# A change to a kernel

A Trainium2 kernel in raw Bass. Each change is traced through the code before it is run; then its result is given, and at the end why.

## The inputs

From the reference program:

~~~python
kernel_name = 'mk_gnn_preln_d2_gnn_r8_c8ffa0'
~~~

The reference program's inputs, by name, type and shape:

~~~text
x: float32 [12500, 256]
src: int32 [200000]
dst: int32 [200000]
edge_attr_64: float32 [200000, 64]
L0_gnn_W1: float32 [256, 256]
L0_gnn_al1: float32 [4, 64]
L0_gnn_ar1: float32 [4, 64]
L0_gnn_W2: float32 [256, 256]
L0_gnn_al2: float32 [4, 64]
L0_gnn_ar2: float32 [4, 64]
L1_gnn_W1: float32 [64, 256]
L1_gnn_b1: float32 [256]
L1_gnn_W2: float32 [256, 256]
L1_gnn_b2: float32 [256]
L1_gnn_U1: float32 [512, 256]
L1_gnn_c1: float32 [256]
L1_gnn_U2: float32 [256, 256]
L1_gnn_c2: float32 [256]
~~~

## The kernel

This version passes the check below. Parts that the changes do not touch are left out, as marked.

~~~python
from contextlib import ExitStack
import concourse.bass as bass
from concourse import mybir
P = 128
F = 256
H = 4
D = F // H
HW = D + 1
ROW = H * HW
NR = 64
U = 16
R = H * U
G4 = 4
# ... lines 14 to 31 left out
class LoopLinked:
    def __init__(self, eng, sem, turn, per):
        self.eng, self.sem, self.turn, self.per, self.n = eng, sem, turn, per, 0
    def run(self, ins):
# ... lines 36 to 38 left out
        self.eng.wait_ge(self.sem, self.turn * self.per + self.n)
# ... lines 40 to 73 left out
def constants(nc, K):
    with ExitStack() as ctx:
# ... lines 76 to 86 left out
        def _(dve):
# ... lines 88 to 91 left out
            link.run(dve.tensor_scalar(K.ident[:, :], K.col[:, :], K.row[:, 0:1], None, ALU.is_equal))
            dve.tensor_copy(K.ident_r[:, :], K.ident[:, :])
# ... lines 94 to 104 left out
            link.run(dve.tensor_copy(K.col3[:, :], K.ident[0:3, 0:3]))
            link.run(dve.memset(K.eps[:, :], EPS))
def pad_edges(nc, S, K, M, src, dst, attr):
    EB, E = S.EB, S.E
    tail = EB * P - E
    with ExitStack() as ctx:
# ... lines 111 to 114 left out
        ahead = sb("ahead", [P, EB], I32)
# ... lines 116 to 130 left out
        def _(sp):
# ... lines 132 to 138 left out
            sp.dma_start(ahead[:, :], M.dst_all[1:EB * P + 1].rearrange("(p c) -> p c", p=P)).then_inc(loaded, 16)
# ... lines 140 to 148 left out
        def _(dve):
# ... lines 150 to 152 left out
            link.run(dve.tensor_tensor(falls[:, :], ahead[:, :], here[:, :], ALU.is_lt))
# ... lines 154 to 156 left out
def sort_edges(nc, S, K, M, attr):
    EB, E = S.EB, S.E
    with ExitStack() as ctx:
# ... lines 160 to 176 left out
        before = sb("before", [P, P])
# ... lines 178 to 187 left out
        passed = sem("passed")
        block = phase_block(nc, ctx, sem)
        def where_unsorted(eng, name, body):
# ... lines 191 to 194 left out
            eng.sem_inc(passed, 1)
        @block.sync
        def _(sp):
            def body():
# ... lines 199 to 211 left out
                with sp.Fori(0, EB) as c:
# ... lines 213 to 215 left out
                    sp.sem_inc(which_free, 1)
            where_unsorted(sp, "sp", body)
        @block.gpsimd
        def _(pool):
            def body():
                pool.iota(number[:, :], [[1, EB]], base=0, channel_multiplier=EB).then_inc(numbered, 1)
                for d in range(2):
                    with pool.Fori(0, EB) as c:
                        hold(pool, sent_up[d], c + 1, passed)
# ... lines 225 to 227 left out
                        pool.sem_inc(sent_free[d], 1)
                with pool.Fori(0, EB) as c:
                    hold(pool, which_up, c + 1, passed)
                    pool.indirect_dma_start(moved[:, :], None, attr, bass.IndirectOffsetOnAxis(which[:, :], 0)).then_inc(gathered, 16)
                    pool.wait_ge(gathered, c * 16 + 16)
                    pool.sem_inc(moved_up, 1)
# ... lines 234 to 246 left out
        def _(dve):
            def body():
# ... lines 249 to 256 left out
                for d in range(2):
# ... lines 258 to 268 left out
                    dve.sem_inc(counts_up[d], 1)
# ... lines 270 to 273 left out
                    dve.sem_inc(sent_free[d], 1)
# ... lines 275 to 289 left out
                dve.sem_inc(which_free, 1)
# ... lines 291 to 294 left out
def visit_tables(nc, S, K, M):
    EB, V, NC, NT, E = S.EB, S.V, S.NC, S.NT, S.E
    W = EB + 1
    CH = 512
    with ExitStack() as ctx:
# ... lines 300 to 331 left out
        turned = ps("turned", [P, 2, 512])
# ... lines 333 to 367 left out
        def _(pe):
# ... lines 369 to 375 left out
            for n, (which, c, w) in enumerate(turns):
                if n >= 2:
                    pe.wait_ge(kept, n - 1)
                for k in range(w):
                    mm = pe.transpose(turned[:, n % 2, k * P:k * P + P], (src_f if which else local)[:, c + k, :], K.ident[:, :])
                mm.then_inc(turned_up, 1)
# ... lines 382 to 390 left out
        def _(act):
            for n, (which, c, w) in enumerate(turns):
                act.wait_ge(turned_up, n + 1)
                out = (src_t if which else local_t)[:, c * P:(c + w) * P]
                act.activation(out, turned[:, n % 2, 0:w * P], ACT.Copy).then_inc(kept, 1)
        @block.vector
        def _(dve):
# ... lines 398 to 405 left out
            link.run(dve.memset(until[:, :], -1.0))
            link.run(dve.memset(skip[:, :], 0.0))
            link.run(dve.scalar_tensor_tensor(junk[0:1, 0:EB], tiles[:, 1, :], 1.0, tiles[:, 0, :], ALU.add, ALU.subtract))
            link.run(dve.tensor_tensor_scan(until[:, 1:W], one[:, 1:W], junk[0:1, 0:EB], 0.0, ALU.mult, ALU.add))
            link.run(dve.tensor_copy(skip[:, 0:1], tiles[:, 0, 0:1]))
            if EB > 1:
                link.run(dve.scalar_tensor_tensor(skip[:, 1:EB], tiles[:, 0, 1:EB], -1.0, tiles[:, 1, 0:EB - 1],
                                                  ALU.add, ALU.subtract))
            dve.sem_inc(rows_up, 1)
            for n, (a, w) in enumerate(chunks * 2):
                dve.wait_ge(edges_in, n + 1)
                out = until_b if n < len(chunks) else skip_b
                dve.tensor_copy(out[:, a:a + w], bcast[:, n % 2, 0:w]).then_inc(broad, 1)
            dve.wait_ge(broad, 2 * len(chunks))
            dve.sem_inc(lists, 1)
            for c in range(NC):
                link.run(dve.scalar_tensor_tensor(junk[:, :], until_b[:, :], number[:, c:c + 1], ones_b[:, :],
                                                  ALU.is_le, ALU.mult, accum_out=count[:, c:c + 1]))
                link.run(dve.scalar_tensor_tensor(junk[:, :], until_b[:, :], number[:, c:c + 1], skip_b[:, :],
                                                  ALU.is_le, ALU.mult, accum_out=tile_v[:, c:c + 1]))
            link.run(dve.tensor_scalar(block_f[:, :], count[:, :], -1.0, EB - 1.0, ALU.add, ALU.min))
            dve.tensor_copy(block_i[:, :], block_f[:, :]).then_inc(lists, 1)
            link.run(dve.tensor_tensor(tile_v[:, :], tile_v[:, :], number[:, :], ALU.add))
            link.run(dve.tensor_scalar(tile_c[:, :], tile_v[:, :], NT - 1.0, None, ALU.min))
            link.run(dve.tensor_scalar(tile_m[:, :], tile_v[:, :], -float(P), None, ALU.mult))
            dve.tensor_copy(tile_i[:, :], tile_c[:, :]).then_inc(lists, 1)
            dve.wait_ge(got, 2 * NC * 16)
            dve.tensor_copy(dst_f[:, :, :], rows_d[:, :, :]).then_inc(local_up, 1)
            link.run(dve.tensor_copy(src_f[:, :, :], rows_s[:, :, :]))
            dve.wait_ge(local_up, 1)
            link.run(dve.tensor_tensor(local[:, :, :], dst_f[:, :, :], tile_m[:, :].unsqueeze(2).broadcast_to([P, NC, P]), ALU.add))
            dve.tensor_copy(local_h[:, :, :], local[:, :, :]).then_inc(local_up, 2)
            dve.wait_ge(prevs, 16)
            link.run(dve.tensor_tensor(same[:, :, :], dst_f[:, :, :], prev_f[:, :, :], ALU.is_equal))
            link.run(dve.tensor_copy(same0[:, :], same[:, :, 0]))
            link.run(dve.tensor_scalar(same[:, :, :], same[:, :, :], -1.0, BIG, ALU.add, ALU.mult))
            dve.tensor_reduce(alike[:, :], same[:, :, 1:P], AX.X, ALU.min)
            dve.tensor_reduce(whole[:, :], same[:, :, :], AX.X, ALU.min).then_inc(cols, 1)
def attention_weights(nc, K, M, W_dram, al, ar, Waug, layer):
    with ExitStack() as ctx:
        sb, ps, sem = allocators(nc, ctx, f"weights{layer}")
        w = sb("w", [P, 2, F])
        a = sb("a", [P, 2, F])
        prod = sb("prod", [P, 2, 2, F])
        loaded, linked = sem("w_loaded"), sem("dve_linked")
        block = phase_block(nc, ctx, sem)
        @block.sync
        def _(sp):
            sp.dma_start(w[:, :, :], W_dram.rearrange("(k p) f -> p k f", p=P)).then_inc(loaded, 16)
            for n, v in enumerate((al, ar)):
                row = v.rearrange("(o h) d -> o (h d)", o=1)
                sp.dma_start(a[:, n, :], row.broadcast_to([P, F])).then_inc(loaded, 16)
        @block.vector
        def _(dve):
            link = Linked(dve, linked)
            dve.wait_ge(loaded, 48)
            for k in range(2):
                row = Waug[:, k, 0:ROW].rearrange("p (h d) -> p h d", d=HW)
                dve.tensor_copy(row[:, :, 0:D], w[:, k, :].rearrange("p (h d) -> p h d", d=D))
                for n in range(2):
                    link.run(dve.tensor_tensor(prod[:, k, n, :], w[:, k, :], a[:, n, :], ALU.mult))
                    out = row[:, :, D] if n == 0 else Waug[:, k, ROW:ROW + H]
                    link.run(dve.tensor_reduce(out, prod[:, k, n, :].rearrange("p (h d) -> p h d", d=D), AX.X, ALU.add))
class Nodes:
    def __init__(self, S):
        self.S, self.turns = S, (S.NT - 2) // (2 * G4)
        self.last = (S.NT - 2, 2 * self.turns, 0, 2, S.LAST)
    def at(self, j, k):
        return j * (2 * G4) + k * G4, j * 2 + k, k % 2, G4, P
    def run(self, eng, group):
        with eng.Fori(0, self.turns) as j:
            for k in range(2):
# ... lines 478 to 499 stand in the diff
    eng.sem_inc(passed, 1)
def half(g, p):
    return g // 2 if isinstance(g, int) else (g - p) // 2
def tiles_of(table, tile, n):
    return table[bass.ds(tile * P, n * P), :].rearrange("(k p) f -> p k f", p=P)
def load_tiles(eng, buf, p, table, tile, n, rows, done):
    eng.dma_start(buf[:, p, 0:n - 1, :], tiles_of(table, tile, n - 1)).then_inc(done, 16)
    eng.dma_start(buf[0:rows, p, n - 1, :], table[bass.ds((tile + n - 1) * P, rows), :]).then_inc(done, 16)
def by_tile_and_head(acc, tile, n):
    return acc[:, bass.ds(tile * ROW, n * ROW)].rearrange("p (k h d) -> p k h d", h=H, d=HW)
def project_nodes(nc, S, K, M, first, x, Waug, er3, acc):
    NT = S.NT
    nodes = Nodes(S)
    with ExitStack() as ctx:
        sb, ps, sem = allocators(nc, ctx, "project1" if first else "project2")
        xin = sb("xin", [P, 2, G4, F]) if first else None
        stats = sb("stats", [P, 2, G4, nc.vector.BN_STATS_DIM])
        mv = sb("mv", [P, 2, G4, 2])
        den = sb("den", [P, 2, G4, H])
        dev = sb("dev", [P, 2, G4])
        scale = sb("scale", [P, 2, G4])
        shift = sb("shift", [P, 2, G4])
        low = sb("low", [P, 2, G4, F])
        h = sb("h", [P, 2, G4, F])
        hT = sb("hT", [P, 2, G4, F])
        row = sb("row", [P, 2, G4, ROW])
        er = sb("er", [P, NT, H])
        rest = sb("rest", [P, NT, H])
        psT = ps("psT", [P, 2, 512])
        psF = ps("psF", [P, G4, 512])
        (used, moments, devs, scales, h_up, low_up, exp_up, turned, hT_up, products, kept, h_free, row_free,
         linked, cleared) = (sem(n) for n in (
             "x_used", "moments", "devs", "scales", "h_up", "low_up", "exp_up", "turned", "hT_up",
             "products", "rows_kept", "h_free", "row_free", "dve_linked", "cleared"))
        split, passed = sem("split"), sem("passed")
        loaded = [sem("loaded0"), sem("loaded1")]
        h_stored, row_stored = ([sem.lasting(f"{n}_stored{p}") for p in range(2)] for n in ("h", "row"))
        TURNED = 2 * G4
        block = phase_block(nc, ctx, sem)
        @block.sync
        def _(sp):
            def group(tile, g, p, n, rows):
                sp.wait_ge(used, g + 1)
                if rows != P:
                    sp.wait_ge(cleared, 1)
                load_tiles(sp, xin, p, x, tile, n, rows, loaded[p])
            if first:
                nodes.run(sp, group)
        @block.gpsimd
        def _(pool):
            def output(tile, g, p, n, rows):
                if not first:
                    hold(pool, h_up, g + 1, passed)
                    pool.dma_start(tiles_of(M.h2, tile, n), h[:, p, 0:n, :]).then_inc(h_stored[p], 16)
                    pool.wait_ge(h_stored[p], half(g, p) * 16 + 16)
                    pool.sem_inc(h_free, 1)
            def table(tile, g, p, n, rows):
                hold(pool, kept, tile + n + G4, passed)
                pool.dma_start(tiles_of(M.table, tile, n), row[:, p, 0:n, :]).then_inc(row_stored[p], 16)
                pool.wait_ge(row_stored[p], half(g, p) * 16 + 16)
                pool.sem_inc(row_free, 1)
            nodes.skewed(pool, [output, table])
        @block.tensor
        def _(pe):
            def product(T, p, k):
                pe.wait_ge(hT_up, T + 3)
                pe.wait_ge(kept, T + 1)
                for c in range(2):
# ... lines 568 to 584 stand in the diff
            act.sem_inc(hT_up, 2)
            if first:
                act.sem_inc(used, 2)
            def front(tile, g, p, n, rows):
                if first:
                    act.wait_ge(moments, g + 1)
                    act.activation(dev[:, p, 0:n], mv[:, p, 0:n, 1], ACT.Sqrt, bias=K.eps[:, 0:1]).then_inc(devs, 1)
                    act.wait_ge(scales, g + 1)
                    act.wait_ge(turned, tile + (TURNED - G4))
# ... lines 594 to 599 stand in the diff
                    act.wait_ge(low_up, g + 1)
                    act.activation(low[:, p, 0:n, :], low[:, p, 0:n, :], ACT.Exp).then_inc(exp_up, 1)
            def back(tile, g, p, n, rows):
# ... lines 603 to 608 stand in the diff
            dve.sem_inc(kept, G4)
            dve.sem_inc(turned, TURNED)
            dve.sem_inc(h_free, 2)
            dve.sem_inc(row_free, 2)
            per = 2 if first else 3
            def normal(tile, g, p, n, rows):
                link = LoopLinked(dve, linked, g, per)
                if rows != P:
                    dve.wait_ge(used, g + 1)
                    dve.memset(xin[:, p, n - 1, :], 0.0).then_inc(cleared, 1)
                dve.wait_ge(loaded[p], half(g, p) * 32 + 32)
                for k in range(n):
                    ins = dve.bn_stats(stats[:, p, k, :], xin[:, p, k, :])
                link.run(ins)
                dve.sem_inc(passed, 1)
                for k in range(n):
                    ins = dve.bn_aggr(mv[:, p, k, :], stats[:, p, k, :])
                ins.then_inc(moments, 1)
                dve.wait_ge(devs, g + 1)
                dve.wait_ge(moments, g + 1)
                link.run(dve.reciprocal(scale[:, p, 0:n], dev[:, p, 0:n]))
                dve.scalar_tensor_tensor(shift[:, p, 0:n], mv[:, p, 0:n, 0], -1.0, scale[:, p, 0:n], ALU.mult, ALU.mult)\
                    .then_inc(scales, 1)
            def mean(tile, g, p, n, rows):
                link = LoopLinked(dve, linked, g, per)
                dve.wait_ge(h_free, g + 1)
                dve.wait_ge(turned, tile + (TURNED - G4))
                sums = by_tile_and_head(acc, tile, n)
                link.run(dve.tensor_scalar(den[:, p, 0:n, :], sums[:, :, :, D], 1e-30, None, ALU.max))
                link.run(dve.reciprocal(den[:, p, 0:n, :], den[:, p, 0:n, :]))
                link.run(dve.tensor_tensor(h[:, p, 0:n, :].rearrange("p k (h d) -> p k h d", d=D), sums[:, :, :, 0:D],
                                           den[:, p, 0:n, :].unsqueeze(3).broadcast_to([P, n, H, D]), ALU.mult))
                dve.tensor_scalar(low[:, p, 0:n, :], h[:, p, 0:n, :], 0.0, None, ALU.min).then_inc(low_up, 1)
            def elu(tile, g, p, n, rows):
                dve.wait_ge(exp_up, g + 1)
                dve.scalar_tensor_tensor(h[:, p, 0:n, :], low[:, p, 0:n, :], -1.0, h[:, p, 0:n, :], ALU.add, ALU.max).then_inc(h_up, 1)
            def keep(tile, g, p, n, rows):
                dve.wait_ge(row_free, g + 1)
                for k in range(n):
                    dve.wait_ge(products, tile + k + 1)
                    dve.tensor_copy(er[:, bass.ds(tile + k, 1), :], psF[:, k, ROW:ROW + H].unsqueeze(1))
                    dve.tensor_copy(row[:, p, k, :], psF[:, k, 0:ROW]).then_inc(kept, 1)
            if first:
                nodes.skewed(dve, [normal, keep])
            else:
                nodes.skewed(dve, [mean, elu, keep])
            dve.wait_ge(kept, NT + G4)
            link = Linked(dve, split)
            link.run(dve.tensor_copy(er3[:, :, 0, :], er[:, :, :]))
            link.run(dve.tensor_tensor(rest[:, :, :], er[:, :, :], er3[:, :, 0, :], ALU.subtract))
            link.run(dve.tensor_copy(er3[:, :, 1, :], rest[:, :, :]))
            link.run(dve.tensor_tensor(er3[:, :, 2, :], rest[:, :, :], er3[:, :, 1, :], ALU.subtract))
def attend(nc, S, K, M, er3, acc, layer):
    NI = S.NI
    TABLES = 9
    with ExitStack() as ctx:
        sb, ps, sem = allocators(nc, ctx, f"attend{layer}")
        G = sb("G", [P, 2, U, ROW])
        hot = sb("hot", [P, 2, U, P])
        hotT = sb("hotT", [P, U, P], BF16)
        index = sb("index", [P, 2, U], I32)
        local_b = sb("local_b", [P, 2, U * P], BF16)
        local_c = sb("local_c", [P, 2, U])
        apart = sb("apart", [R, 2, P + 1])
        whole = sb("whole", [H, 2, U])
        alike = sb("alike", [H, 2, U])
        goes_on = sb("goes_on", [H, 2, U + 1])
        tile_r = sb("tile_r", [1, S.V], I32)
        el = sb("el", [P, R])
        er = sb("er", [P, R])
        run = sb("run", [R, P])
        top = sb("top", [R, P])
        ends = sb("ends", [R, 2, U])
        last = sb("last", [H, 1])
# ... lines 683 to 749 left out
        def _(pool):
            def gather(j, p, before=None):
                hold(pool, index_up[p], j * 16 + 16, passed_pool)
                for u in range(U):
                    if before is not None and u % 2 == 0:
                        hold(pool, summed, before * U + u + 2, passed_pool)
# ... lines 756 to 765 left out
        def _(pe):
            regs = [pe.alloc_register(f"pe{layer}_tile{u}") for u in range(U)]
            parts = er3.rearrange("p t k h -> p (t k h)")
            def prepare(i, p):
                pe.load(regs, tile_r[0:1, bass.ds(i * U, U)])
                hold(pe, el_up, i + 1, passed_pe)
                pe.transpose(elT, el[:, :], K.ident[:, :]).then_inc(el_turned, 1)
                yield
                pe.wait_ge(hotT_up, i + 1)
                for u in range(U):
                    t = pe.snap(regs[u], min_val=0, max_val=S.NT - 1)
                    mm = pe.matmul(psE[:, u * 3 * H:u * 3 * H + 3 * H], hotT[:, u, :], parts[:, bass.ds(t * (3 * H), 3 * H)],
                                   start=True, stop=True)
                mm.then_inc(er_up, 1)
                yield
                hold(pe, ends_up, i + 1, passed_pe)
                pe.matmul(ends_p, K.head_of[:, :], ends[:, :, :], start=True, stop=True).then_inc(ends_in, 1)
                yield
                hold(pe, around_up, i + 1, passed_pe)
                pe.matmul(start_p, K.rows_of[:, :], around[:, :, :], start=True, stop=True).then_inc(start_in, 1)
                yield
                hold(pe, top_up, i + 1, passed_pe)
                pe.transpose(top_p, top[:, :], K.ident[0:R, 0:R])
                pe.transpose(old_p, start[:, 0:1], K.ident[0:R, 0:R]).then_inc(top_turned, 1)
                yield
                hold(pe, shrunk_up, i + 1, passed_pe)
                pe.matmul(keep_p, K.ones[:, :], shrink[:, :], start=True, stop=True).then_inc(keep_in, 1)
                yield
# ... lines 794 to 802 left out
            with pe.Fori(0, NI // 2) as j:
                for p in range(2):
# ... lines 805 to 807 left out
                    for u in range(U):
                        sums(i, p, u)
                        if u in after:
                            next(steps, None)
# ... lines 812 to 832 left out
        def _(dve):
            regs = [dve.alloc_register(f"dve{layer}_tile{u}") for u in range(U)]
            LINKS = 16
            def prepare(i, p, j):
# ... lines 837 to 843 left out
                yield
                dve.wait_ge(gathered[p], j * (16 * U) + 16 * U)
                dve.tensor_copy(by_head(el[:, :]), el_of(p)).then_inc(el_up, 1)
                yield
# ... lines 848 to 852 left out
                yield
                dve.wait_ge(ends_in, i + 1)
                link.run(dve.tensor_copy(last[:, :], carry[:, U:U + 1]))
                dve.tensor_copy(carry[:, 0:1], last[:, :])
                dve.tensor_tensor_scan(carry[:, 1:U + 1], whole[:, p, :], ends_p[:, 0:U], last[:, 0:1], ALU.add, ALU.max)
# ... lines 858 to 860 left out
                yield
# ... lines 862 to 865 left out
                yield
# ... lines 867 to 872 left out
                yield
# ... lines 874 to 881 left out
                yield
                for n in range(2):
# ... lines 884 to 886 left out
                    yield
# ... lines 888 to 890 left out
                yield
# ... lines 892 to 897 left out
                yield
            def add(i, p, u):
                t = dve.snap(regs[u], min_val=0, max_val=S.NT - 1)
                if u == 0:
                    dve.wait_ge(keep_up, i + 1)
                dve.wait_ge(summed, i * U + u + 1)
                dve.wait_ge(added, i * U + (u + CREDIT))
                if u == 0:
                    for h in range(H):
                        s = acc[:, bass.ds(t * ROW + h * HW, HW)]
                        ins = dve.scalar_tensor_tensor(s, s, keep[:, p, h:h + 1], psP[:, u % BANKS, h * HW:h * HW + HW],
                                                       ALU.mult, ALU.add)
                else:
                    s = acc[:, bass.ds(t * ROW, ROW)]
                    ins = dve.tensor_tensor(s, s, psP[:, u % BANKS, 0:ROW], ALU.add)
                ins.then_inc(added, 1)
            dve.memset(apart[:, :, P:P + 1], 0.0)
            dve.memset(back[:, :], -BIG)
            dve.memset(carry[:, :], -BIG).then_inc(ready, 1)
            dve.wait_ge(ready, 1)
            dve.memset(acc[:, :], 0.0).then_inc(added, CREDIT)
            dve.wait_ge(tiles_up, 16)
            for _ in prepare(0, 0, 0):
                pass
            after = {0, 2, 4, 5, 6, 7, 8, 10, 12, 13, 14}
            with dve.Fori(0, NI // 2) as j:
                for p in range(2):
                    i = j * 2 + p
                    steps = prepare(i + 1, 1 - p, j + p)
                    dve.load(regs, tile_r[0:1, bass.ds(i * U, U)])
                    for u in range(U):
                        add(i, p, u)
                        if u in after:
                            next(steps, None)
                    for _ in steps:
                        pass
            dve.wait_ge(added, NI * U + CREDIT)
def renew_nodes(nc, S, K, M, x, acc):
    nodes = Nodes(S)
    with ExitStack() as ctx:
        sb, ps, sem = allocators(nc, ctx, "renew")
        xin = sb("xin", [P, 2, G4, F])
        hin = sb("hin", [P, 2, G4, F])
        q = sb("q", [P, 2, G4, F])
        low = sb("low", [P, 2, G4, F])
        r = sb("r", [P, 2, G4, F])
        h = sb("h", [P, 2, G4, F])
        xh = sb("xh", [P, 2, G4, F])
        stats = sb("stats", [P, 2, G4, nc.vector.BN_STATS_DIM])
        mv = sb("mv", [P, 2, G4, 2])
        den = sb("den", [P, 2, G4, H])
        dev = sb("dev", [P, 2, G4])
        scale = sb("scale", [P, 2, G4])
        shift = sb("shift", [P, 2, G4])
        x_used, h_used, moments, devs, scales, h_up, low_up, exp_up, xh_up, out_free, mean_linked, elu_linked, cleared = (
            sem(n) for n in ("x_used", "h_used", "moments", "devs", "scales", "h_up", "low_up", "exp_up", "xh_up",
                             "out_free", "mean_linked", "elu_linked", "cleared"))
        passed = sem("passed")
        x_loaded, h_loaded = ([sem(f"{n}_loaded{p}") for p in range(2)] for n in ("x", "h"))
        stored = [sem.lasting("stored0"), sem.lasting("stored1")]
        block = phase_block(nc, ctx, sem)
        @block.sync
        def _(sp):
            def load_h(tile, g, p, n, rows):
                sp.wait_ge(h_used, g + 1)
                sp.dma_start(hin[:, p, 0:n, :], tiles_of(M.h2, tile, n)).then_inc(h_loaded[p], 16)
            def load_x(tile, g, p, n, rows):
                sp.wait_ge(x_used, g + 1)
                if rows != P:
                    sp.wait_ge(cleared, 1)
                load_tiles(sp, xin, p, x, tile, n, rows, x_loaded[p])
            nodes.skewed(sp, [load_h, load_x])
        @block.gpsimd
        def _(pool):
            def group(tile, g, p, n, rows):
                hold(pool, h_up, tile + n, passed)
                pool.dma_start(tiles_of(M.h3, tile, n), h[:, p, 0:n, :]).then_inc(stored[p], 16)
                hold(pool, xh_up, g + 1, passed)
                pool.dma_start(tiles_of(M.xh, tile, n), xh[:, p, 0:n, :]).then_inc(stored[p], 16)
                pool.wait_ge(stored[p], half(g, p) * 32 + 32)
                pool.sem_inc(out_free, 1)
            nodes.run(pool, group)
        @block.scalar
        def _(act):
            def exp(tile, g, p, n, rows):
                act.wait_ge(low_up, g + 1)
                act.activation(low[:, p, 0:n, :], low[:, p, 0:n, :], ACT.Exp).then_inc(exp_up, 1)
            def normal(tile, g, p, n, rows):
                act.wait_ge(moments, g + 1)
                act.activation(dev[:, p, 0:n], mv[:, p, 0:n, 1], ACT.Sqrt, bias=K.eps[:, 0:1]).then_inc(devs, 1)
                act.wait_ge(scales, g + 1)
                act.wait_ge(out_free, g + 1)
                for k in range(n):
                    act.activation(h[:, p, k, :], r[:, p, k, :], ACT.Relu, bias=shift[:, p, k:k + 1],
                                   scale=scale[:, p, k:k + 1]).then_inc(h_up, 1)
            nodes.skewed(act, [exp, normal])
        @block.vector
        def _(dve):
            dve.sem_inc(x_used, 2)
            dve.sem_inc(h_used, 2)
            dve.sem_inc(out_free, 2)
            def mean(tile, g, p, n, rows):
                link = LoopLinked(dve, mean_linked, g, 4)
                sums = by_tile_and_head(acc, tile, n)
                link.run(dve.tensor_scalar(den[:, p, 0:n, :], sums[:, :, :, D], 1e-30, None, ALU.max))
                link.run(dve.reciprocal(den[:, p, 0:n, :], den[:, p, 0:n, :]))
                link.run(dve.tensor_tensor(q[:, p, 0:n, :].rearrange("p k (h d) -> p k h d", d=D), sums[:, :, :, 0:D],
                                           den[:, p, 0:n, :].unsqueeze(3).broadcast_to([P, n, H, D]), ALU.mult))
                dve.wait_ge(h_loaded[p], half(g, p) * 16 + 16)
                link.run(dve.tensor_tensor(q[:, p, 0:n, :], q[:, p, 0:n, :], hin[:, p, 0:n, :], ALU.add))
                dve.sem_inc(h_used, 1)
                dve.tensor_scalar(low[:, p, 0:n, :], q[:, p, 0:n, :], 0.0, None, ALU.min).then_inc(low_up, 1)
            def elu(tile, g, p, n, rows):
                link = LoopLinked(dve, elu_linked, g, 4)
                if rows != P:
                    dve.wait_ge(x_used, g + 1)
                    dve.memset(xin[:, p, n - 1, :], 0.0).then_inc(cleared, 1)
                dve.wait_ge(exp_up, g + 1)
                link.run(dve.scalar_tensor_tensor(r[:, p, 0:n, :], low[:, p, 0:n, :], -1.0, q[:, p, 0:n, :], ALU.add, ALU.max))
                dve.wait_ge(x_loaded[p], half(g, p) * 32 + 32)
                link.run(dve.tensor_tensor(r[:, p, 0:n, :], r[:, p, 0:n, :], xin[:, p, 0:n, :], ALU.add))
                dve.sem_inc(x_used, 1)
                for k in range(n):
                    ins = dve.bn_stats(stats[:, p, k, :], r[:, p, k, :])
                link.run(ins)
                dve.sem_inc(passed, 1)
                for k in range(n):
                    ins = dve.bn_aggr(mv[:, p, k, :], stats[:, p, k, :])
                ins.then_inc(moments, 1)
                dve.wait_ge(devs, g + 1)
                link.run(dve.reciprocal(scale[:, p, 0:n], dev[:, p, 0:n]))
                dve.scalar_tensor_tensor(shift[:, p, 0:n], mv[:, p, 0:n, 0], -1.0, scale[:, p, 0:n], ALU.mult, ALU.mult)\
                    .then_inc(scales, 1)
            def add(tile, g, p, n, rows):
                dve.wait_ge(out_free, g + 1)
                dve.wait_ge(h_up, tile + n)
                dve.tensor_tensor(xh[:, p, 0:n, :], r[:, p, 0:n, :], h[:, p, 0:n, :], ALU.add).then_inc(xh_up, 1)
            nodes.skewed(dve, [mean, elu, add])
def split_bias(dve, link, K, out, b3, part, rest):
    link.run(dve.tensor_copy(part[:, :], b3[:, :]))
    for k in range(3):
        link.run(dve.tensor_scalar(rest[:, 1, :], part[:, :], K.col3[:, k:k + 1], None, ALU.mult))
        if k == 0:
            link.run(dve.tensor_copy(out[:, :], rest[:, 1, :]))
        else:
            link.run(dve.tensor_tensor(out[:, :], out[:, :], rest[:, 1, :], ALU.add))
        if k < 2:
            link.run(dve.tensor_tensor(b3[:, :], b3[:, :], part[:, :], ALU.subtract))
            link.run(dve.tensor_copy(part[:, :], b3[:, :]))
def split_exactly(dve, link, high, low, rest, x, done=None):
    link.run(dve.tensor_scalar(rest.bitcast(I32), x.bitcast(I32), -4096, None, ALU.bitwise_and))
    dve.tensor_copy(high, rest)
    ins = dve.tensor_tensor(low, x, rest, ALU.subtract)
    if done is None:
        link.run(ins)
    else:
        ins.then_inc(done, 1)
def pass_messages(nc, S, K, M, attr, W1_d, b1_d, W2_d, b2_d, acc):
    NI = S.NI
    Q = 4
    with ExitStack() as ctx:
        sb, ps, sem = allocators(nc, ctx, "messages")
        G = sb("G", [P, 2, U, F])
        hot = sb("hot", [P, 2, U, P])
        index = sb("index", [P, 2, U], I32)
        local_c = sb("local_c", [P, 2, U])
        rbf = sb("rbf", [P, 2, U, NR])
        halves = sb("halves", [P, 2, Q, 2, NR], F32R)
        leading = sb("leading", [P, Q, NR])
        rbfT = sb("rbfT", [P, Q * P], F32R)
        hidden = sb("hidden", [P, 2, 2, Q * P])
        gate_free = sem("gate_free")
        gate = sb("gate", [P, 2, 2, F])
        tile_r = sb("tile_r", [1, S.V], I32)
        block_r = sb("block_r", [1, S.V], I32)
        W1 = sb("W1", [P, F])
        W1_part = sb("W1_part", [P, 2, F], F32R)
        W1_high = sb("W1_high", [P, F])
        W2 = sb("W2", [P, 2, F])
        b1 = sb("b1", [P, 2])
        b2 = sb("b2", [3, F])
        b2_3 = sb("b2_3", [3, F], BF16)
        part = sb("part", [3, F], BF16)
        rest = sb("rest", [3, 2, F])
        psX = ps("psX", [P, 512])
        psH = ps("psH", [P, 2, 512])
        psG = ps("psG", [P, 2, 512])
        psP = ps("psP", [P, 2, 2, F])
        index_up, tables_up = ([sem(f"{n}{p}") for p in range(2)] for n in ("index_up", "tables_up"))
        gathered = [sem.lasting(f"gathered{p}") for p in range(2)]
        (lists_up, weights_up, ready, hot_up, halves_up, turned, rbfT_up, hidden_in, hidden_up, gate_in, gate_up, weighed, summed,
         added, linked) = (sem(n) for n in (
             "lists_up", "weights_up", "ready", "hot_up", "halves_up", "attributes_turned", "rbfT_up", "hidden_in", "hidden_up", "gate_in",
# ... lines 1091 to 1127 left out
        def _(pool):
            def gather(j, p, before=None):
                hold(pool, index_up[p], j * 16 + 16, passed_pool)
                for u in range(U):
                    if before is not None:
                        hold(pool, summed, before * U + u + 1, passed_pool)
# ... lines 1134 to 1143 left out
        def _(pe):
            def turn(q, s):
                if not (isinstance(q, int) and q == 0):
                    pe.wait_ge(rbfT_up, q)
                pe.wait_ge(halves_up, q + 1)
                for k in range(Q):
                    both = halves[:, s % 2, k, :, :].rearrange("p a r -> p (a r)")
                    mm = pe.matmul(psX[:, k * P:k * P + P], both, K.ident_r[:, :], start=True, stop=True)
                mm.then_inc(turned, 1)
            def first(q):
                pe.wait_ge(rbfT_up, q + 1)
                if not (isinstance(q, int) and q == 0):
                    pe.wait_ge(hidden_up, 2 * q)
                for m in range(2):
                    for n in range(2):
                        mm = pe.matmul(psH[:, m, :], W1_part[:, n, m * P:m * P + P], rbfT[:, :],
                                       start=(n == 0), stop=(n == 1))
                    mm.then_inc(hidden_in, 1)
            def second(q, c, s):
                if c == 0:
                    pe.wait_ge(hidden_up, 2 * q + 2)
                pe.wait_ge(gate_up, 2 * q + c + 1)
                for k in range(2):
                    out = psG[:, c, k * F:k * F + F]
                    e = (c * 2 + k) * P
                    pe.matmul(out, K.ones3[:, :], b2_3[:, :], start=True, stop=False)
                    for m in range(2):
                        mm = pe.matmul(out, hidden[:, s % 2, m, e:e + P], W2[:, m, :], start=False, stop=(m == 1))
                mm.then_inc(gate_in, 1)
# ... lines 1173 to 1180 left out
            turn(0, 0)
            first(0)
            turn(1, 1)
            second(0, 0, 0)
            first(1)
            second(0, 1, 0)
            with pe.Fori(0, NI // 2) as j:
                for p in range(2):
                    for s in range(U // Q):
                        q = j * (2 * U // Q) + (p * (U // Q) + s)
                        turn(q + 2, s)
                        second(q + 1, 0, s + 1)
                        pe.wait_ge(hot_up, q + 1)
                        sums(q, p, s, 0)
                        first(q + 2)
                        second(q + 1, 1, s + 1)
                        sums(q, p, s, 1)
        @block.scalar
        def _(act):
# ... lines 1200 to 1211 left out
            act.sem_inc(gate_up, 2)
# ... lines 1213 to 1219 left out
        def _(dve):
# ... lines 1221 to 1224 left out
            dve.sem_inc(gate_free, 2)
            split_exactly(dve, link, W1_part[:, 0, :], W1_part[:, 1, :], W1_high[:, :], W1[:, :])
            dve.sem_inc(ready, 1)
            dve.wait_ge(lists_up, 32)
            regs = [dve.alloc_register(f"dve_block{u}") for u in range(U)]
            def halve(q, p, s, j):
                if s == 0:
                    dve.wait_ge(tables_up[p], j * (16 * (U + 1)) + 16 * (U + 1))
                if not (isinstance(q, int) and q < 2):
                    dve.wait_ge(turned, q - 1)
                if not (isinstance(q, int) and q == 0):
# ... lines 1236 to 1239 left out
            def turn(q):
                dve.wait_ge(turned, q + 1)
                if not (isinstance(q, int) and q == 0):
                    dve.wait_ge(hidden_in, 2 * q)
                dve.tensor_copy(rbfT[:, :], psX[:, :]).then_inc(rbfT_up, 1)
# ... lines 1245 to 1251 left out
            def freed(q, c):
                dve.wait_ge(weighed, 2 * q + c + 1)
                dve.sem_inc(gate_free, 1)
# ... lines 1255 to 1266 left out
            turn(0)
            halve(2, 0, 2, 0)
            turn(1)
# ... lines 1270 to 1274 left out
            with dve.Fori(0, NI // 2) as j:
                for p in range(2):
                    i = j * 2 + p
                    dve.load(regs, tile_r[0:1, bass.ds(i * U, U)])
                    for s in range(U // Q):
                        q = j * (2 * U // Q) + (p * (U // Q) + s)
                        def at(ahead):
                            k = p * (U // Q) + s + ahead
                            return k // (U // Q) % 2, k % (U // Q), j + 1 if k >= 2 * (U // Q) else j
                        turn(q + 2)
                        weigh(q + 1, 0, *at(1))
# ... lines 1286 to 1290 left out
                        halve(q + 3, *at(3))
                        weigh(q + 1, 1, *at(1))
# ... lines 1293 to 1295 left out
def finish_nodes(nc, S, K, M, U1_d, c1_d, U2_d, c2_d, acc, out):
    nodes = Nodes(S)
    with ExitStack() as ctx:
# ... lines 1299 to 1312 left out
        psT = ps("psT", [P, 2, 512])
        psH = ps("psH", [P, 2, 512])
        psO = ps("psO", [P, 2, 512])
        (weights_up, ready, agg_up, turned, both_up, hidden_in, hidden_up, products, res_up, out_free, in_free, linked) = (
            sem(n) for n in ("weights_up", "ready", "agg_up", "turned", "both_up", "hidden_in", "hidden_up", "products", "res_up",
# ... lines 1318 to 1334 left out
        def _(pool):
            def group(tile, g, p, n, rows):
                pool.wait_ge(res_up, tile + n + 2)
                pool.sem_inc(in_free, 1)
# ... lines 1339 to 1341 left out
                pool.sem_inc(out_free, 1)
            nodes.run(pool, group)
        @block.tensor
        def _(pe):
            pe.wait_ge(ready, 1)
            def turn(T, g, p, k):
                if k == 0:
                    pe.wait_ge(loaded[p], half(g, p) * 32 + 32)
                pe.wait_ge(agg_up, T + 1)
                if not (isinstance(T, int) and T < 2):
                    pe.wait_ge(both_up, T - 1)
                for c in range(4):
                    rows = hin[:, p, k, c * P:c * P + P] if c < 2 else agg[:, k % 2, c % 2 * P:c % 2 * P + P]
                    mm = pe.transpose(psT[:, k % 2, c * P:c * P + P], rows, K.ident[:, :])
                mm.then_inc(turned, 1)
            def first(T, k):
                pe.wait_ge(both_up, T + 1)
                pe.wait_ge(hidden_up, T + 1)
                for m in range(2):
                    for c in range(4):
                        mm = pe.matmul(psH[:, k % 2, m * P:m * P + P], U1[:, c, m * P:m * P + P], both[:, k % 2, c, :],
                                       start=(c == 0), stop=(c == 3))
                mm.then_inc(hidden_in, 1)
            def second(T, k):
                pe.wait_ge(hidden_up, T + 3)
                pe.wait_ge(res_up, T + 1)
                pe.matmul(psO[:, k % 2, 0:F], K.ones3[:, :], c2_3[:, :], start=True, stop=False)
                for m in range(2):
                    mm = pe.matmul(psO[:, k % 2, 0:F], act1[:, k % 2, m, :], U2[:, m, :], start=False, stop=(m == 1))
                mm.then_inc(products, 1)
            turn(0, 0, 0, 0)
            turn(1, 0, 0, 1)
            first(0, 0)
            def group(tile, g, p, n, rows):
                for k in range(n):
                    if k + 2 < n:
                        turn(tile + (k + 2), g, p, k + 2)
                    elif n == G4:
                        turn(tile + (k + 2), g + 1, 1 - p, k + 2 - n)
                    if k + 1 < n or n == G4:
                        first(tile + (k + 1), k + 1)
                    second(tile + k, k)
            nodes.run(pe, group)
        @block.scalar
        def _(act):
            act.sem_inc(hidden_up, 2)
            act.wait_ge(weights_up, 64)
            def halve(T, k):
                if not (isinstance(T, int) and T < 2):
                    act.wait_ge(turned, T - 1)
                act.activation(agg[:, k % 2, :], acc[:, bass.ds(T * F, F)], ACT.Copy, scale=0.5).then_inc(agg_up, 1)
            halve(0, 0)
            halve(1, 1)
            def group(tile, g, p, n, rows):
                for k in range(n):
                    T = tile + k
                    if k + 2 < n or n == G4:
                        halve(tile + (k + 2), k)
                    act.wait_ge(hidden_in, T + 1)
# ... lines 1401 to 1405 left out
        def _(dve):
# ... lines 1407 to 1409 left out
            dve.sem_inc(ready, 1)
            dve.sem_inc(res_up, 2)
            dve.sem_inc(in_free, 2)
            dve.sem_inc(out_free, 2)
            def copy(T, k):
                dve.wait_ge(turned, T + 1)
                if not (isinstance(T, int) and T < 2):
                    dve.wait_ge(hidden_in, T - 1)
                dve.tensor_copy(both[:, k % 2, :, :], psT[:, k % 2, :].rearrange("p (c e) -> p c e", c=4)).then_inc(both_up, 1)
# ... lines 1419 to 1455 left out
def build(nc, x, src, dst, attr, W1, al1, ar1, W2, al2, ar2, V1, b1, V2, b2, U1, c1, U2, c2, out):
    S = Sizes(x.shape[0], src.shape[0])
    M = Memory(nc, S)
    with ExitStack() as ctx:
        outer[0] = ctx
        sb, _, sem = allocators(nc, ctx, "all")
        K = Patterns()
        K.col = sb("col", [P, P])
        K.row = sb("rown", [P, 1])
        K.ident = sb("ident", [P, P])
        K.hu = sb("hu", [R, 2])
        K.head_of = sb("head_of", [R, H])
        K.visit_of = sb("visit_of", [R, U])
        K.rows_of = sb("rows_of", [H, R])
        K.ones = sb("ones", [1, P])
        K.ones3 = sb("ones3", [3, P], BF16)
        K.col3 = sb("col3", [3, 3])
        K.eps = sb("eps", [P, 1])
        K.every = sb("every", [P, P])
        K.ident_r = sb("ident_r", [P, P], F32R)
        K.unsorted = sb("unsorted", [1, 1], I32)
# ... lines 1477 to 1511 left out
~~~

## The check

Each version is built for the chip and then run in the instruction-level simulator with its race detector on. The run must end, and the outputs must be finite and agree with the reference within bounds. A version can fail by a data race, a semaphore race, a deadlock, NaN or inf, wrong values, a read of memory that it has not written, or a refusal by the build. The simulator fills memory that was never written with NaN and refuses most reads of bytes that still belong to an earlier tile.

## Change 1, to the kernel above

~~~diff
--- before.py
+++ after.py
@@ -478,22 +478,24 @@
                 group(*self.at(j, k))
         group(*self.last)
     def skewed(self, eng, stages):
-        stages = [stages[n] if n < len(stages) else lambda *_: None for n in range(3)]
-        first, second, third = stages
-        first(*self.at(0, 0))
-        first(*self.at(0, 1))
-        second(*self.at(0, 0))
+        first, second, third = [stages[n] if n < len(stages) else lambda *_: None for n in range(3)]
+        def together(*runs):
+            runs = [r for r in runs if r is not None]
+            while runs:
+                runs = [r for r in runs if next(r, self) is not self]
+        together(first(*self.at(0, 0)))
+        together(first(*self.at(0, 1)), second(*self.at(0, 0)))
         with eng.Fori(0, self.turns - 1) as j:
             for k in range(2):
-                first(*self.at(j, k + 2))
+                ahead = first(*self.at(j, k + 2))
                 third(*self.at(j, k))
-                second(*self.at(j, k + 1))
+                together(ahead, second(*self.at(j, k + 1)))
         j = self.turns - 1
-        first(*self.last)
+        ahead = first(*self.last)
         third(*self.at(j, 0))
-        second(*self.at(j, 1))
+        together(ahead, second(*self.at(j, 1)))
         third(*self.at(j, 1))
-        second(*self.last)
+        together(second(*self.last))
         third(*self.last)
 def hold(eng, sem, value, passed):
     eng.wait_ge(sem, value)
@@ -568,17 +570,22 @@
                     mm = pe.matmul(psF[:, k, 0:ROW + H], hT[:, p, k, c * P:c * P + P], Waug[:, c, :],
                                    start=(c == 0), stop=(c == 1))
                 mm.then_inc(products, 1)
+            def turn(T, g, p, k):
+                pe.wait_ge(h_up, T + 1 if first else g + 1)
+                if not (isinstance(T, int) and T < 2):
+                    pe.wait_ge(hT_up, T + 1)
+                for c in range(2):
+                    mm = pe.transpose(psT[:, k % 2, c * P:c * P + P], h[:, p, k, c * P:c * P + P], K.ident[:, :])
+                mm.then_inc(turned, 1)
+            turn(0, 0, 0, 0)
+            turn(1, 0, 0, 1)
             def group(tile, g, p, n, rows):
                 for k in range(n):
-                    T = tile + k
-                    pe.wait_ge(h_up, tile + k + 1 if first else g + 1)
-                    pe.wait_ge(hT_up, T + 1)
-                    for c in range(2):
-                        mm = pe.transpose(psT[:, k % 2, c * P:c * P + P], h[:, p, k, c * P:c * P + P], K.ident[:, :])
-                    mm.then_inc(turned, 1)
-                    if k:
-                        product(T - 1, p, k - 1)
-                product(tile + n - 1, p, n - 1)
+                    if k + 2 < n:
+                        turn(tile + (k + 2), g, p, k + 2)
+                    elif n == G4:
+                        turn(tile + (k + 2), g + 1, 1 - p, k + 2 - n)
+                    product(tile + k, p, k)
             nodes.run(pe, group)
         @block.scalar
         def _(act):
@@ -594,6 +601,7 @@
                     for k in range(n):
                         act.activation(h[:, p, k, :], xin[:, p, k, :], ACT.Relu, bias=shift[:, p, k:k + 1],
                                        scale=scale[:, p, k:k + 1]).then_inc(h_up, 1)
+                        yield
                     act.wait_ge(h_up, tile + n)
                     act.sem_inc(used, 1)
                 else:
@@ -603,6 +611,7 @@
                 for k in range(n):
                     act.wait_ge(turned, tile + k + (1 + TURNED))
                     act.activation(hT[:, p, k, :], psT[:, k % 2, 0:F], ACT.Copy).then_inc(hT_up, 1)
+                    yield
             nodes.skewed(act, [front, back])
         @block.vector
         def _(dve):
~~~

### Trace

1. Hunks in order.
 - `Nodes.skewed`: adds `together`, which steps generator stages in turn and drops `None`. First and second stages pass through it, third stages stay plain calls. Affects project_nodes (pool, act, dve) and renew_nodes.
 - PE in project_nodes: new `turn(T, g, p, k)` writes psT[:, k % 2], waits `h_up` and `hT_up`, increments `turned`. It runs two tiles ahead of `product`, across the group border.
 - ACT `front`: a `yield` after each Relu tile, in the `first` branch only.
 - ACT `back`: a `yield` after each hT copy.

2. Does `together` lose or double a stage? A plain function runs when its argument is evaluated and returns `None`, which is filtered. A generator yields `None`, which `is not self`, so it is kept; at its end `next(r, self)` gives `self` and it is dropped. `front` is a generator for both values of `first`, because it contains a `yield`. The only generator stages are `front` and `back`, at positions first and second. The third on ACT is the lambda, so no bare call leaves a generator unrun. For DVE, pool and renew_nodes the order is still first, third, second. This closes.

3. Tile coverage in PE. `turn(0)` and `turn(1)` come first. In group 0 (n=4): k=0 turns 2, k=1 turns 3, k=2 turns tile 4 with g+1=1 and half 1-p, k=3 turns tile 5. The last full group turns NT-2 and NT-1. The last group (n=2) turns nothing, since neither `k + 2 < n` nor `n == G4` holds. Every tile is turned once, in order. This closes.

4. psT reuse. `turn(T)` waits `hT_up` T+1; with `act.sem_inc(hT_up, 2)` that means T-1 copies done, so tile T-2, the last user of bank T % 2, has been read. Tiles are even at k=0, so k % 2 equals T % 2. Tiles 0 and 1 skip the wait on first use of their banks, and both wait `h_up`. This closes.

5. hT and h reuse. hT[p, k] repeats every 8 tiles. `back` waits `turned` for tile T, and turn(T) is issued after product(T-3). The Trainium skill states that matmuls start and complete in program order, so product(T-8) has read its bytes. `front` waits `turned` at `tile + (TURNED - G4)`: for g=2, tile 8, that is 12, less the initial 8 gives 4 transposes, all of group 0. h half 0 is free. This closes too.

6. First projection, liveness. ACT runs front(0) whole, then front(1) interleaved with back(0). PE turn(2) needs `h_up` 3 and one copy; product(0) needs `hT_up` 3. Turn(4), before product(2), needs `h_up` 5, which is front(1) k=0, issued ahead of back(0) k=0. Turn(5) needs `h_up` 6, front(1) k=1. Does front(1) depend on products 2 and 3? It needs `moments` 2 and `scales` 2 from normal(1). DVE order is normal(0), normal(1), keep(0), so normal(1) precedes keep(0). No cycle. Middle trip: front(2) needs normal(2), after keep(0), whose products 0 to 3 need only back(0) and two tiles of front(1). At the end turn(NT-2) and turn(NT-1) need front(last), interleaved with back of the last full group as front(1) is with back(0). The first projection runs through.

7. Initial counts: `dve.sem_inc(turned, TURNED)` against PE increments. turn(0) waits `h_up` 1, which follows `moments` from DVE (or elu on DVE when not first), after that sem_inc. The order holds.

8. Second projection (`first` false): here `h_up` rises once per group, at the end of `elu`: `.then_inc(h_up, 1)`, and `turn` waits `g + 1`. None of the printed starting increments (`kept`, `turned`, `h_free`, `row_free` on DVE; `hT_up` on ACT) raises `h_up`. DVE runs `nodes.skewed(dve, [mean, elu, keep])`, with keep as third. The order is mean(0); mean(1), elu(0); then in the first trip mean(2), keep(0), elu(1).

9. Running it. After elu(0), `h_up` = 1. PE does turn(0), turn(1). ACT has done Exp for groups 0 and 1 (the else branch has no yield, so front(1) finishes in one step) and then back(0) copies tiles. PE turn(2), product(0), turn(3), product(1) all proceed; `products` = 2. mean(2) needs `h_free` 3, supplied by pool's store of group 0, and `turned` 12, supplied by turns 0 to 3. It proceeds.

10. PE at k=2 of group 0: `elif n == G4` issues turn(4, 1, 1, 0), whose first line waits `h_up` ≥ 2. That needs elu(1). PE's queue holds product(2) behind this wait. DVE is in keep(0): k=0 and k=1 pass, then k=2 executes `dve.wait_ge(products, tile + k + 1)`, that is 3. Only product(2) gives the third increment. elu(1) stands after keep(0) in DVE program order.

11. Can anything escape? The Trainium skill says TensorE pulls only weight loads ahead and keeps matmuls in order, so product(2) does not pass turn(4). ACT cannot help: exp_up for group 1 is already up, but elu(1) is on DVE. The tail gives first(last), third(at(j, 0)), second(at(j, 1)): there too keep precedes the next group's elu. The removed arrangement issued products 2 and 3 before any wait on group 1's `h_up`; the new look-ahead across the group border puts that wait in front of them.

12. The call of project_nodes with `first` false is among the lines left out, but the `"project2"` name, the second-layer branches and the store to M.h2 that renew_nodes reads show it is used.

13. Weighing: no race or bad read appeared in the first projection. The second stops on every schedule: PE waits for elu(1), DVE waits in keep(0) for product(2). The forecast is a deadlock in project2, group 0, tile 2.

Verdict before the run: it deadlocks (chance of passing: 3 in 100).

### Result

The version deadlocked.

~~~text
DeadlockException: Deadlock detected!
simulate(): machine quiescent with 6 timeline(s) still parked — deadlock:
  Core 0: DVE waits for PE, PE waits for DVE.
  The program has branches, so an instruction said to be still to come may never run.
  Core 0: DVE is stuck at I-10181 (FusedRegOps, just before kernel.py:658): project2_products (Sem221) is 2 and must be >= 3. PE I-3885 (Matmult, kernel.py:570) adds 1 on each pass of its loop, and PE is stuck in that loop at I-3902; 9 more instructions would add to it.
  Core 0: PE is stuck at I-3902 (RegisterAlu, just before kernel.py:578): project2_h_up (Sem216) is 1 and must be >= 2. DVE I-4172 (TensorScalarPtr, kernel.py:653) would add 1, but comes 7 instructions after I-10181, where DVE is stuck; 3 more instructions would add to it.
  Core 0: SP is stuck at I-4320 (EventSemaphore): barrier_Pool_Activation_PE_DVE_SP_release (Sem97) is 0 and must be >= 1. PL I-4323 (EventSemaphore, just before kernel.py:71) would add 4, but comes 44 instructions after I-3752, where PL is stuck; 9 more instructions would add to it.
  Core 0: PL is stuck at I-3752 (EventSemaphore, just before kernel.py:555): project2_h_up (Sem216) is 1 and must be >= 2. DVE I-4172 (TensorScalarPtr, kernel.py:653) would add 1, but comes 7 instructions after I-10181, where DVE is stuck; 3 more instructions would add to it.
  Core 0: ACT is stuck at I-4003 (Activation, kernel.py:613): project2_turned (Sem219) is 12 and must be >= 13. PE I-3879 (Matmult, kernel.py:578) adds 1 on each pass of its loop, and PE is stuck in that loop at I-3902; 7 more instructions would add to it.
~~~

## Trying a fix

Steps 8 to 11 found this fault: DVE, in keep(0), needs project2_products 3 and has 2; PE, at turn(4), needs project2_h_up 2 and has 1. A repair must run elu(g+1) before keep(g), also at the last group. Reordering DVE preserves the cross-border look-ahead; moving turns later would lose it.

~~~diff
--- before.py
+++ after.py
@@ -478,5 +478,5 @@
                 group(*self.at(j, k))
         group(*self.last)
-    def skewed(self, eng, stages):
+    def skewed(self, eng, stages, early=False):
         first, second, third = [stages[n] if n < len(stages) else lambda *_: None for n in range(3)]
         def together(*runs):
@@ -484,17 +484,18 @@
             while runs:
                 runs = [r for r in runs if next(r, self) is not self]
+        def trail(ahead, middle, oldest):
+            if not early:
+                third(*oldest)
+            together(ahead, second(*middle))
+            if early:
+                third(*oldest)
         together(first(*self.at(0, 0)))
         together(first(*self.at(0, 1)), second(*self.at(0, 0)))
         with eng.Fori(0, self.turns - 1) as j:
             for k in range(2):
-                ahead = first(*self.at(j, k + 2))
-                third(*self.at(j, k))
-                together(ahead, second(*self.at(j, k + 1)))
+                trail(first(*self.at(j, k + 2)), self.at(j, k + 1), self.at(j, k))
         j = self.turns - 1
-        ahead = first(*self.last)
-        third(*self.at(j, 0))
-        together(ahead, second(*self.at(j, 1)))
-        third(*self.at(j, 1))
-        together(second(*self.last))
+        trail(first(*self.last), self.at(j, 1), self.at(j, 0))
+        trail(None, self.last, self.at(j, 1))
         third(*self.last)
 def hold(eng, sem, value, passed):
@@ -661,5 +662,5 @@
                 nodes.skewed(dve, [normal, keep])
             else:
-                nodes.skewed(dve, [mean, elu, keep])
+                nodes.skewed(dve, [mean, elu, keep], early=True)
             dve.wait_ge(kept, NT + G4)
             link = Linked(dve, split)
~~~

DVE now runs mean(2), elu(1), keep(0). mean(2) needs only turns 0 to 3, and Exp of group 1 is already available, so turn(4) gets h_up 2 and product(2) follows. The tail likewise runs elu(last) before keep of the previous group. Counts are unchanged, and mean still guards h through turned and h_free. The remaining risk is a race that the stop hid, in hT reuse or in left-out code. Chance of passing: 88 in 100.

The patched version passed the check.

The run confirms that project2 and the rest now finish; the patched version was not run on a chip. The patch cures the fault without added waits, keeping the look-ahead and the interleaving. It gives up keep(g) ahead of elu(g+1) on DVE. No hunk was run alone. The forecast's "mean(2) needs only turns 0 to 3" is false: `dve.wait_ge(h_free, g + 1)` also needs the store of group 0. Its "A repair must run elu(g+1) before keep(g)" is too strict: issuing all four products of a group before the wait on the next group's `h_up`, as the kernel before the change did, also removes this cycle, at the cost of the look-ahead across the border.

## Why change 1 failed

The deciding rule is in the code: on PE and on DVE, the wait stands in program order before the increment that the other queue needs. The Trainium skill keeps matmuls in program order and DVE strictly FIFO, so a chip would hang too (not run).

keep before elu also stood in the passing kernel. There PE issued all four products of a group before waiting on the next group's `h_up`.

The trace in hindsight. Steps 8 to 11 decided it: `h_up` counted per group in project2, the cross-border `turn` placed before product(2), and keep(0) placed before elu(1). The open doubt in step 12, that the second-layer call stands on left-out lines, is settled by the `project2_` semaphore names. Step 6's finding that the first projection runs through is supported: the stop came in project2, and the patched version, which leaves the first projection's order alone, passed.

To carry over. When a producer's look-ahead is made to cross a group border, check in every mode whether its new wait is counted per tile or per group, and whether the consumer engine reaches the matching increment before it needs work queued behind that wait.
